# Two causal-attention layers, each followed by a routed expert feed-forward network

A Trainium2 kernel in raw Bass, and a series of changes to it. Each change is traced through the code, then its result is given.

The kernel runs two layers over four batches: 16-head causal attention with position rows in the first layer and rotary tables in the second, then an expert feed-forward for the 1024 routed rows of one batch. The sync engine issues the plain DMAs, the tensor engine projects, scores and sums, the scalar engine does exponentials and PSUM copies, the vector engine does norms, row maxima and normalisation, and the pool engine splits maxima and scatters and gathers rows. Queries and keys are cut into bf16 parts that are stacked in four rotating slots, while `probs` has eight slots and `PROJECTIONS` fixes how projections and the first maxima interleave. Every cross-engine order is a hand-written semaphore count, many of them formed by `upto`, which adds batch and layer offsets to a count per head or tile.

## The inputs

The reference program's inputs, by name, type and shape:

~~~text
L0_attn_a_x: float32 [4, 2048, 256]
L0_attn_a_Wq: float32 [256, 256]
L0_attn_a_bq: float32 [256]
L0_attn_a_Wk: float32 [256, 256]
L0_attn_a_bk: float32 [256]
L0_attn_a_Wv: float32 [256, 256]
L0_attn_a_bv: float32 [256]
L0_attn_a_Wo: float32 [256, 256]
L0_attn_a_bo: float32 [256]
L0_attn_b_W_KQV: float32 [768, 256]
L0_attn_b_W_O: float32 [256, 256]
L0_ffn_scores: float32 [1024, 8]
L0_ffn_expert_weights: float32 [1024, 2]
L0_ffn_expert_indices: int32 [1024, 2]
L0_ffn_w1: float32 [8, 256, 1024]
L0_ffn_w2: float32 [8, 1024, 256]
L0_ffn_bias: float32 [256]
~~~

## The kernel

This version passes the check below. Parts that the changes do not touch are left out, as marked.

~~~python
from contextlib import ExitStack
import numpy as np
import concourse.bass as bass
from concourse import mybir
F32 = mybir.dt.float32
BF16 = mybir.dt.bfloat16
I32 = mybir.dt.int32
ALU = mybir.AluOpType
ACT = mybir.ActivationFunctionType
AX_X = mybir.AxisListType.X
P = 128
B, L, D = 4, 2048, 256
H, DH = 16, 16
KD = D // P
TT = L // P
QW = 512
NQ = L // QW
E, FF, TOPK = 8, 1024, 2
FT = 1024
NFT = FT // P
NF = FF // P
ET = 2 * P
ETILES = (FT * TOPK + E * (ET - 1)) // ET
assert ETILES % 2
J = NFT * TOPK
ROUTED = 2
EPS = 1e-5
MASKED = -1e30
LOWEST = -3.0e38
SLOTS = 4
GROUP = 4
NPART = 6
Q_PARTS = (0, 0, 0, 1, 1, 2)
K_PARTS = (0, 1, 2, 0, 1, 0)
POS = 12
UNITS = sum(4 * (qt + 1) for qt in range(NQ))
BLOCKS = sum(4 * (qt + 1) for qt in range(NQ))
LOADS = 2 * NPART
CONSTS = 16 * 13
BLOCK = [(qt, kb, max(0, P * (kb - 4 * qt))) for qt in reversed(range(NQ)) for kb in range(4 * qt + 4)]
UNIT = [(qb, kc, QW if kc < qt else P * (qb - 4 * qt + 1))
        for qt in reversed(range(NQ)) for qb in range(4 * qt, 4 * qt + 4) for kc in range(qt + 1)]
HI_UNITS = sum(1 for qb, _, _ in UNIT if qb >= TT // 2)
LO, HI = -1, -2
LO_STEP, HI_STEP = 5, 32
FIRST_LO = next(n for n, x in enumerate(BLOCK) if x[0] == 1)
def stream(with_next):
    return [([n] if with_next else []) + ([LO] if n == LO_STEP else []) +
            ([HI] if with_next and n == HI_STEP else []) for n in range(BLOCKS)]
FIRST_HI = 36
FIRST_STREAM = list(range(FIRST_HI)) + [HI] + list(range(FIRST_HI, UNITS))
ITEMS = UNITS + 2
MBANKS = 3
assert ITEMS % MBANKS == 0
LAST_GROUP = {3: 3, 6: 2, 8: 1, 9: 0}
FIRST_GROUP = {0: 3, 4: 2, 7: 1, 9: 0}
GROUPS = BLOCKS // 4
ROT = 8
PV_LAG = 6
SUM_STEP, TURN_STEP = 5, 7
ACC_STEP = {19: 3, 31: 2, 39: 1}
def steps_of(h):
    return [(0, n) for n in range(ROT, BLOCKS)] + [(1, n) for n in range(ROT)]
def projections():
    seq = [("q", u) for u in range(2 * NQ)] + [("v", t) for t in range(TT // 2)]
    rest = [x for i in range(TT // 2) for x in (("v", TT // 2 + i), ("q", 2 * NQ + i))]
    done = 0
    for i, x in enumerate(rest):
        seq.append(x)
        while done < len(FIRST_STREAM) * (i + 1) // len(rest):
            seq.append(("m", done))
            done += 1
    return seq
PROJECTIONS = projections()
JOBS = [x for x in PROJECTIONS if x[0] != "m"]
def build(nc, x_in, w_a, wo_a, bqk_a, bv_a, bo_a, w_b, wo_b, tri_in, ramp_in, cos_t, sin_t, q_pos, k_pos, ones_rows,
          ident_in, mask_in, sel_in, e_w, e_idx, w1, w2, fbias, out):
    x_a = nc.dram_tensor("x_after_a", (B * L, D), F32, kind="Internal").ap()
    x_raw = nc.dram_tensor("x_before_ffn", (B * FT, D), F32, kind="Internal").ap()
    xs = nc.dram_tensor("rows_by_expert", (ETILES * ET, D), F32, kind="Internal").ap()
    ys = nc.dram_tensor("ffn_by_expert", (ETILES * ET, D), F32, kind="Internal").ap()
    with ExitStack() as ctx:
        def sb(name, shape, dt=F32):
            return ctx.enter_context(nc.sbuf_tensor(name, shape, dt))
        def sem(name):
            return ctx.enter_context(nc.semaphore(name))
        xb = sb("xb", [P, TT, D])
        xn = sb("xn", [P, TT, D])
        xT_f = sb("xT", [P, KD * L])
        parts_f = sb("parts", [P, 12 * L // 2])
        stack_f = sb("stacks", [P, 2 * SLOTS * L // 2])
        v_all = sb("v_all", [P, TT, D])
        v_head = sb("v_head", [P, 2, TT, 2 * DH])
        probs = sb("probs", [P, 8, QW])
# ... lines 95 to 140 left out
        hid = parts_f[:, 0:NF * ET].rearrange("p (f n) -> p f n", f=NF)
        xs_sb, xsT, ys_sb = (parts_f[:, NF * ET + i * 4 * D:NF * ET + (i + 1) * 4 * D]
                             .rearrange("p (s c n) -> p s c n", s=2, c=2) for i in range(3))
        picked = v_all
        def part(proj, half, i):
            return parts[:, (half * 2 + proj) * 3 + i, :]
        def q_stack(s):
            return stacks[:, 2 * s, :]
        def k_stack(s):
            return stacks[:, 2 * s + 1, :]
        ps_s = ctx.enter_context(nc.psum_tensor("ps_s", [P, 3, QW], F32))
        ps_m = ctx.enter_context(nc.psum_tensor("ps_m", [P, MBANKS, QW], F32))
        ps_acc = ctx.enter_context(nc.psum_tensor("ps_acc", [P, QW], F32))
        ps_o = ctx.enter_context(nc.psum_tensor("ps_o", [P, QW], F32))
        c_ps = [ps_m[:, i, 0:P // 2].bitcast(BF16) for i in range(MBANKS)]
        def ring(i):
            return (ps_s[:, 0, :], ps_s[:, 1, :], ps_s[:, 2, :], ps_acc[:, :])[i % 4]
        y_bank = (ps_m[:, 2, 0:D], ps_o[:, 0:D])
        def s_bank(j, n):
            return (n + j) % 3, (1, 4, 4)[n] if j == 0 and n < 3 else 3
        passed = sem("passed")
        consts_in = sem("consts_in")
        weights_in = sem("weights_in")
        xb_in = sem("xb_in")
        xn_in = sem("xn_in")
        x_stored = sem("x_stored")
        ones_in = sem("ones_in")
        rope_in = sem("rope_in")
        q_scaled = sem("q_scaled")
        stack_in = [sem(f"stack_in{s}") for s in range(SLOTS)]
        rows_in = [[sem(f"rows_in{g}{s}") for s in range(SLOTS)] for g in range(2)]
        dve_step = sem("dve_step")
        pool_step = sem("pool_step")
        var_ready = sem("var_ready")
        sd_ready = sem("sd_ready")
        rstd_out = sem("rstd_out")
        xn_ready = sem("xn_ready")
# ... lines 178 to 227 left out
        c_row = (POS + 16 * NPART, 16 * NPART)
        assert H == TT == 4 * NQ
        def upto(per, ly, b16, n, more=0):
            return b16 * per + (per * (ly * B * H + n) + more)
        def item_count(ly, hb, h, at):
            if h is None:
                return upto(ITEMS, ly, hb, 0, at)
            return upto(ITEMS, ly, hb, h, len(FIRST_STREAM) + at)
        def turned(ly, b16, n):
            return b16 + (ly * B * TT + n)
        def item_at(more, n):
            return sum(len(x) for x in stream(more)[:n])
        def freed(ly, b16, kind, i):
            return ((res_out, rotated)[ly] if kind == "q" else v_ready,
                    b16 + (i + 1 if ly and kind == "q" else ly * B * TT + i + 1))
        block = ctx.enter_context(nc.Block())
        @block.sync
        def _(sp):
            for dst, src in ((identf[:, :], ident_in[0]), (identb[:, :], ident_in[1]), (mask[:, :], mask_in[0]), (early[:, :], mask_in[1]),
                             (sel[:, :], sel_in), (bv_bc, bv_a), (bo_bc, bo_a), (fb_bc[:, :], fbias),
                             (bqk[:, :, :], bqk_a), (tri, tri_in), (ramp, ramp_in),
                             (ewt[:, :, :], e_w.rearrange("(t p) k -> p t k", p=P)),
                             (eix[:, :, :], e_idx.rearrange("(t p) k -> p t k", p=P))):
                sp.dma_start(dst, src).then_inc(consts_in, 16)
            sp.dma_start(xn[:, :, :], x_in.rearrange("(b t p) d -> p b t d", p=P, t=TT)[:, 0, :, :]).then_inc(xn_in, 16)
            def weights(ly):
                w, w_o = ((w_a, wo_a), (w_b, wo_b))[ly]
                n = w.shape[1]
                sp.dma_start(wqkv[:, :, 0:n], w.rearrange("(k p) n -> p k n", p=P)).then_inc(weights_in, 16)
                sp.dma_start(wo[:, :, :], w_o.rearrange("(k p) n -> p k n", p=P)).then_inc(weights_in, 16)
            def ones_rows_of_k(ly):
                for s in range(SLOTS):
                    sp.dma_start(k_stack(s)[c_row[ly]:c_row[ly] + 3, :], ones_rows).then_inc(ones_in, 16)
            weights(0)
            def load_stack(ly, b16, h):
                s = h % SLOTS
                half, r = h // 8, 16 * (h % 8)
                sp.wait_ge(stack_free, upto(1, ly, b16, h, 1))
                sp.sem_inc(passed, 1)
                if h % 8 == 0:
                    sp.wait_ge(qk_split, upto(1, ly, b16, 8 * half + 8))
                for stack, source, proj in ((q_stack(s), Q_PARTS, 0), (k_stack(s), K_PARTS, 1)):
                    for g, i in enumerate(source):
                        to = prod_row[ly] + 16 * g
                        sp.dma_start(stack[to:to + 16, :], part(proj, half, i)[r:r + 16, :]).then_inc(stack_in[s], 16)
                if ly == 0:
                    sp.dma_start(q_stack(s)[0:POS, :], q_pos[h]).then_inc(stack_in[s], 16)
                    sp.dma_start(k_stack(s)[0:POS, :], k_pos[h]).then_inc(stack_in[s], 16)
            def load_rows(ly, b16, h, g):
                s = h % SLOTS
                first = (TT // 2 * P, 0)[g]
                if g:
                    before = item_count(ly, b16, h, LO_STEP + 1 if h + 1 < H else 0)
                elif h == 0:
                    before = item_count(ly, b16, None, FIRST_HI)
                else:
                    before = item_count(ly, b16, h - 1, HI_STEP + 2)
                sp.wait_ge(item_used, before + 1)
                for i in range(3):
                    row = q_stack(s)[c_row[ly] + i:c_row[ly] + i + 1, first:first + TT // 2 * P]
                    sp.dma_start(row, crow[TT // 2 * i:TT // 2 * (i + 1), g, :]).then_inc(rows_in[g][s], 16)
            def rows_of(x, b, n=TT):
                return x.rearrange("(b t p) d -> p b t d", p=P, t=n)[:, bass.ds(b, 1), :, :]\
                    .rearrange("p o t d -> p (o t) d")
            sp.wait_ge(pool_step, 3)
            for i in range(2):
                rows = slice(i * (ETILES * ET // 2), (i + 1) * (ETILES * ET // 2))
                sp.dma_start(xs[rows, :].rearrange("(p t) d -> p t d", p=P), v_all[:, 0:ETILES * ET // 2 // P, :])\
                    .then_inc(xs_zeroed, 16)
            for dst, src in ((cosb[:, :], cos_t), (sinb[:, :], sin_t)):
                sp.dma_start(dst, src).then_inc(rope_in, 16)
            def expert(i):
                return sp.value_load(expert_of[0:1, bass.ds(i, 1)], min_val=0, max_val=E - 1)
            def expert_w1(i, s):
                sp.dma_start(w1_sb[:, s, :, :], w1[bass.ds(expert(i), 1), :, :]
                             .rearrange("o (k p) f -> p (o k) f", p=P)).then_inc(ew_in[s], 16)
            def expert_w2(i, s):
                sp.dma_start(w2_sb[:, s, :, :], w2[bass.ds(expert(i), 1), :, :]
                             .rearrange("o (f p) d -> p (o f) d", p=P)).then_inc(ew_in[s], 16)
            def slots(x, i):
                return x.rearrange("(i c p) d -> p i c d", p=P, c=2)[:, bass.ds(i, 1), :, :]\
                    .rearrange("p o c d -> p (o c) d")
            def store_ys(ly, i, s):
                sp.wait_ge(ys_out, 2 * i + (ly * 2 * ETILES + 3))
                sp.sem_inc(passed, 1)
                sp.dma_start(slots(ys, i), ys_sb[:, s, :, :]).then_inc(ys_stored[s], 16)
            stored = 32 * B + 16
            def batch(ly, b, last):
                b16 = b * TT
                x_from = (x_in, x_a)[ly]
                for h in range(3):
                    load_stack(ly, b16, h)
                load_rows(ly, b16, 0, 0)
                load_rows(ly, b16, 0, 1)
                sp.wait_ge(x_stored, b * 32 + (ly * stored + 1))
                sp.sem_inc(passed, 1)
                sp.dma_start(xb[:, :, :], rows_of(x_from, b)).then_inc(xb_in, 16)
                sp.wait_ge(xn_turned, turned(ly, b16, TT))
                sp.sem_inc(passed, 1)
                if last:
                    sp.dma_start(xn[:, 0:NFT, :], rows_of(x_raw, ROUTED, NFT)).then_inc(xn_in, 16)
                else:
                    sp.dma_start(xn[:, :, :], rows_of(x_from, b + 1)).then_inc(xn_in, 16)
                for h in range(H):
                    if h + 3 < H:
                        load_stack(ly, b16, h + 3)
                    if h + 1 < H:
                        load_rows(ly, b16, h + 1, 0)
                        load_rows(ly, b16, h + 1, 1)
                if last:
                    sp.wait_ge(table_ready, 2)
                    for k in range(SLOTS):
                        sp.wait_ge(stack_free, upto(1, ly, b16, H - SLOTS + k + 1, SLOTS))
                        (expert_w1, expert_w2)[k // 2](k % 2, k % 2)
                sp.wait_ge((x_ready, y_added)[ly], upto(1, ly, b16, TT))
                sp.sem_inc(passed, 1)
                sp.dma_start(rows_of(x_raw, b, NFT), xb[:, 0:NFT, :]).then_inc(x_stored, 16)
                sp.wait_ge(x_staged, upto(1, ly, b16, TT))
                sp.sem_inc(passed, 1)
                sp.dma_start(rows_of((x_a, out)[ly], b), staged).then_inc(x_stored, 16)
            for ly in range(2):
                ones_rows_of_k(ly)
                with sp.Fori(0, B - 1) as b:
                    batch(ly, b, False)
                batch(ly, B - 1, True)
                for s in range(2):
                    if s == 0:
                        sp.wait_ge(xs_scattered, (ly + 1) * 16 * J)
                    sp.dma_start(xs_sb[:, s, :, :], slots(xs, s)).then_inc(xs_in[s], 16)
                sp.wait_ge(x_stored, ly * stored + 32 * B + 1)
                sp.dma_start(xb[:, 0:NFT, :], rows_of(x_raw, ROUTED, NFT)).then_inc(xb_in, 16)
                if ly == 0:
                    sp.dma_start(xn[:, :, :], rows_of(x_a, 0)).then_inc(xn_in, 16)
                    weights(1)
                def next_tile(i, s):
                    sp.wait_ge(fy_mm, 2 * i + (ly * 2 * ETILES - 2))
                    sp.sem_inc(passed, 1)
                    sp.dma_start(xs_sb[:, s, :, :], slots(xs, i)).then_inc(xs_in[s], 16)
                    expert_w1(i, s)
                    expert_w2(i, s)
                    store_ys(ly, i - 2, s)
                with sp.Fori(1, ETILES // 2) as ip:
                    for s in range(2):
                        next_tile(2 * ip + s, s)
                next_tile(ETILES - 1, 0)
                store_ys(ly, ETILES - 2, 1)
                store_ys(ly, ETILES - 1, 0)
                sp.wait_ge(ffn_out, (ly + 1) * NFT)
                to = (x_a, out)[ly][ROUTED * L:ROUTED * L + FT, :].rearrange("(t p) d -> p t d", p=P)
                sp.dma_start(to, xb[:, 0:NFT, :]).then_inc(x_stored, 16)
            sp.wait_ge(x_stored, 2 * stored + 1)
        @block.gpsimd
        def _(pool):
            pool.memset(v_head[:, :, :, :], 1.0).then_inc(pool_step, 1)
            pool.memset(zeros[:, :], 0.0).then_inc(pool_step, 1)
            pool.memset(v_all[:, :, :], 0.0).then_inc(pool_step, 1)
            pool.wait_ge(pool_step, 3)
            steps = 3
            per_group = 3
            def copy_v_head(slot, h):
                pool.sem_inc(passed, 1)
                pool.tensor_copy(v_head[:, slot, :, 0:DH], v_all[:, :, bass.ds(DH * h, DH)])\
                    .then_inc(v_head_ready, 1)
            def split_max(ly, hb, h, g):
                cols = (slice(TT // 2, TT), slice(0, TT // 2))[g]
                pool.wait_ge(m_ready, upto(2, ly, hb, h, g + 1))
                pool.sem_inc(passed, 1)
                pool.tensor_copy(cpart[:, g, 0, :], negmax[:, cols]).then_inc(pool_step, 1)
                pool.wait_ge(pool_step, upto(2 * per_group, ly, hb, h, steps + g * per_group + 1))
                pool.tensor_tensor(cres[:, g, :], negmax[:, cols], cpart[:, g, 0, :], ALU.subtract)\
                    .then_inc(pool_step, 1)
                pool.wait_ge(pool_step, upto(2 * per_group, ly, hb, h, steps + g * per_group + 2))
                pool.sem_inc(passed, 1)
                pool.tensor_copy(cpart[:, g, 1, :], cres[:, g, :]).then_inc(pool_step, 1)
                pool.wait_ge(pool_step, upto(2 * per_group, ly, hb, h, steps + g * per_group + 3))
                pool.tensor_tensor(cpart[:, g, 2, :], cres[:, g, :], cpart[:, g, 1, :], ALU.subtract)\
                    .then_inc(c_ready, 1)
            def head(ly, hb, h, slot, col_head):
                split_max(ly, hb, h, 0)
                split_max(ly, hb, h, 1)
                copy_v_head(slot, col_head)
            def batch(ly, b, last):
                b16 = b * TT
                for u in range(4 * NQ):
                    if ly:
                        pool.wait_ge(rotated, b16 + (u + 1))
                        if u >= 2:
                            pool.wait_ge(res_out, upto(1, ly, b16, u - 1))
                        pool.tensor_tensor(qf[:, u % 2, :], rot1[:, u % 2, :], rot2[:, u % 2, :], ALU.add)\
                            .then_inc(roped, 1)
                    else:
                        half, proj, n = u // 8, u // 4 % 2, u % 4
                        p2, p3 = (part(proj, half, i)[:, n * QW:(n + 1) * QW] for i in (1, 2))
                        pool.wait_ge(part2_out, upto(1, ly, b16, u + 1))
                        pool.tensor_tensor(p3, res[:, u % 2, :], p2, ALU.subtract).then_inc(qk_split, 1)
                    if u == 13:
                        split_max(ly, b16, 0, 0)
                pool.wait_ge(v_ready, upto(1, ly, b16, TT))
                copy_v_head(0, 0)
                split_max(ly, b16, 0, 1)
                with pool.Fori(0, (H - 2) // 2) as i:
                    hb = b16 + 2 * i
                    for j in range(2):
                        head(ly, hb, j + 1, (j + 1) % 2, 2 * i + j + 1)
                head(ly, b16, H - 1, (H - 1) % 2, H - 1)
                if last:
                    pool.wait_ge(table_ready, 2)
                    pool.wait_ge(xs_zeroed, 32)
                    pool.wait_ge(xn_ready, (ly + 1) * (B + 1) * TT)
                    for j in range(J):
                        pool.indirect_dma_start(xs[:, :], bass.IndirectOffsetOnAxis(ap=slot_of[:, j:j + 1], axis=0),
                                                xn[:, j // TOPK, :], None).then_inc(xs_scattered, 16)
                for t in range(TT):
                    pool.wait_ge((x_ready, y_added)[ly], upto(1, ly, b16, t + 1))
                    pool.tensor_tensor(staged[:, t, :], xb[:, t, :], fb_bc[:, :], ALU.add).then_inc(x_staged, 1)
            for ly in range(2):
# ... lines 444 to 448 left out
                for j in range(J):
                    j = j % NFT * TOPK + j // NFT
                    pool.indirect_dma_start(picked[:, j, :], None, ys[:, :],
                                            bass.IndirectOffsetOnAxis(ap=slot_of[:, j:j + 1], axis=0))\
                        .then_inc(picked_in[j % TOPK], 16)
        @block.scalar
        def _(act):
            def turn_out(ly, b16, n):
                for t in range(n):
                    act.wait_ge(xn_turned, turned(ly, b16, t + 1))
                    act.activation(xT[:, :, t * P:(t + 1) * P],
                                   ps_m[:, t % MBANKS, 0:D].rearrange("p (k n) -> p k n", k=KD), ACT.Copy)\
                        .then_inc(xT_ready, 1)
            def std(norm):
                act.wait_ge(var_ready, norm + 1)
                act.activation(sd[:, :], vpe[:, :], ACT.Sqrt).then_inc(sd_ready, 1)
            def acc_evac(ly, hb, h, qt):
                act.wait_ge(pv_mm, upto(GROUPS, ly, hb, h, {3: 4, 2: 7, 1: 9, 0: 10}[qt]))
                if qt == NQ - 1:
                    act.wait_ge(sum_mm, upto(1, ly, hb, h, 1))
                act.activation(acc_sb[:, qt, :], ps_acc[:, :], ACT.Copy).then_inc(acc_out, 1)
            def exp_block(ly, hb, h, j, n, opening):
                qt, kb, q0 = BLOCK[n]
                act.wait_ge(s_mm, upto(BLOCKS, ly, hb, h, n + 1))
                if not opening or n >= 8:
                    act.wait_ge(pv_mm, upto(GROUPS, ly, hb, h, n // 4 - 1))
                act.activation(probs[:, n % 8, 0:QW - q0], ps_s[:, s_bank(j, n)[0], q0:QW], ACT.Exp)\
                    .then_inc(exp_done, 1)
            def head(ly, hb, h, j, more, after):
                for dh, n in steps_of(h):
                    if not dh or more:
                        exp_block(ly, hb, h + dh, (j + dh) % GROUP, n, False)
                    if not dh and n in ACC_STEP:
                        acc_evac(ly, hb, h, ACC_STEP[n])
                    if not more and not dh and n == 28:
                        std(after)
                    if dh and n == 3:
                        acc_evac(ly, hb, h, 0)
                    if dh and n == SUM_STEP + 1:
                        act.wait_ge(sum_mm, upto(1, ly, hb, h, 2))
                        act.activation(osum[:, :], ps_o[:, :], ACT.Copy).then_inc(sum_out, 1)
            def place(u, i):
                half, proj, n = u // 8, u // 4 % 2, u % 4
                return part(proj, half, i)[:, n * QW:(n + 1) * QW]
            def part1(ly, b16, u):
                half, proj = u // 8, u // 4 % 2
                if u == 2 * NQ:
                    act.wait_ge(x_stored, b16 * 2 + (ly * (32 * B + 16) + 1))
                if ly == 0:
                    act.wait_ge(qk_mm, upto(1, ly, b16, u + 1))
                    act.activation(place(u, 0), ring(JOBS.index(("q", u))), ACT.Identity,
                                   bias=bqk[:, proj, half:half + 1]).then_inc(part1_out, 1)
                else:
                    act.wait_ge(roped, b16 + (u + 1))
                    act.activation(place(u, 0), qf[:, u % 2, :], ACT.Copy).then_inc(part1_out, 1)
            def part2(ly, b16, u):
                act.wait_ge(res_out, upto(1, ly, b16, u + 1))
                act.activation(place(u, 1), res[:, u % 2, :], ACT.Copy).then_inc(part2_out, 1)
            act.wait_ge(consts_in, CONSTS)
            act.activation(bqk[:, 0, :], bqk[:, 0, :], ACT.Copy, scale=DH ** -0.5).then_inc(q_scaled, 1)
            for ly in range(2):
                act.wait_ge(weights_in, 32 * (ly + 1))
# ... lines 511 to 552 left out
                def turn_slots(i, s):
                    act.wait_ge(xs_turned, i + (ly * ETILES + 1))
                    act.activation(xsT[:, s, :, :], ps_m[:, s, :].rearrange("p (k n) -> p k n", k=KD), ACT.Copy)\
                        .then_inc(xsT_ready, 1)
                def hidden(i, s, more):
                    for f in range(NF):
                        act.wait_ge(h_mm, i * NF + (ly * ETILES * NF + f + 1))
                        act.activation(hid[:, f, :], ring(f)[:, 0:ET], ACT.Gelu).then_inc(gelu_out, 1)
                    if more:
                        turn_slots(i + 1, 1 - s)
# ... lines 563 to 568 left out
        def _(pe):
            pe.wait_ge(consts_in, CONSTS)
            pe.wait_ge(pool_step, 2)
            pe.sem_inc(stack_free, SLOTS)
            for done in (acc_out, sum_mm, o_norm, x_stored, ys_out):
# ... lines 574 to 581 left out
            def turn_xn(ly, b16, n):
                for t in range(n):
                    pe.wait_ge(xn_ready, b16 + (ly * (B + 1) * TT + t + 1))
                    if t >= MBANKS:
                        pe.wait_ge(xT_ready, turned(ly, b16, t - MBANKS + 1))
                    for k in range(KD):
                        mm = pe.transpose(ps_m[:, t % MBANKS, k * P:(k + 1) * P], xn[:, t, k * P:(k + 1) * P],
                                          identf[:, :])
                    mm.then_inc(xn_turned, 1)
# ... lines 591 to 612 left out
            def item(ly, hb, h, at, what, slot):
# ... lines 614 to 629 left out
                pe.matmul(ps_m[:, bank, 0:w], q_stack(slot)[0:rows, qb * P:(qb + 1) * P],
                          k_stack(slot)[0:rows, kc * QW:kc * QW + w], start=True, stop=True).then_inc(item_mm, 1)
            def stack_count(ly, hb, h, slot):
                per_a, per_b = 16 * (LOADS + 2), 16 * LOADS
                per = (per_a, per_b)[ly]
                before = per_a * B * (H // SLOTS) if ly else 0
                return hb * (per // SLOTS) + (before + per // SLOTS * (h - slot) + per)
            def rows_count(ly, hb, h, slot):
                per = 16 * 3
                return hb * (per // SLOTS) + per // SLOTS * (ly * B * H + h - slot + SLOTS)
            def scores(ly, hb, h, n, slot, opening):
                qt, kb, q0 = BLOCK[n]
                rows = c_row[ly] + 3
# ... lines 643 to 655 left out
            def times_v(ly, hb, h, g, slot):
                fresh = g in FIRST_GROUP
                if fresh:
                    pe.wait_ge(acc_out, upto(NQ, ly, hb, h, NQ - FIRST_GROUP[g]))
                if g == GROUPS - 1:
                    pe.matmul(ps_acc[:, :], zeros[0:P // 2, :], q_stack(slot)[0:P // 2, 0:QW], start=True, stop=False,
                              skip_group_check=True).then_inc(stack_free, 1)
                    fresh = False
                pe.wait_ge(exp_done, upto(BLOCKS, ly, hb, h, 4 * g + 4))
# ... lines 665 to 677 left out
            def sum_up(ly, hb, h):
                pe.wait_ge(acc_out, upto(NQ, ly, hb, h, NQ + 1))
                pe.wait_ge(o_norm, upto(1, ly, hb, h, 1))
                for qt in range(NQ):
                    mm = pe.matmul(ps_o[32 * qt:32 * qt + 32, :], sel[:, :], acc_sb[:, qt, :], start=True, stop=True)
                mm.then_inc(sum_mm, 1)
            def turn_sum(ly, hb, h):
                pe.wait_ge(sum_out, upto(1, ly, hb, h, 1))
                for c in range(4):
                    mm = pe.transpose(ps_o[:, c * P:(c + 1) * P], osum[:, c * P:(c + 1) * P], identf[:, :])
                mm.then_inc(o_mm, 1)
            def one_block(ly, hb, h, n, slot, more, opening):
                scores(ly, hb, h, n, slot, opening)
                at = item_at(more, n)
                for what in stream(more)[n]:
                    item(ly, hb, h, at, what, (slot + 1) % SLOTS)
                    at += 1
                if n >= PV_LAG and (n - PV_LAG) % 4 == 0:
                    times_v(ly, hb, h, (n - PV_LAG) // 4, slot)
# ... lines 697 to 709 left out
            for ly in range(2):
                pe.wait_ge(weights_in, 32 * (ly + 1))
                pe.wait_ge(q_scaled, (2, 4)[ly])
                pe.wait_ge(ones_in, 16 * SLOTS * (ly + 1))
                with pe.Fori(0, B) as b:
                    b16 = b * TT
# ... lines 716 to 723 left out
                    pe.wait_ge(v_ready, upto(1, ly, b16, TT))
                    pe.wait_ge(*freed(ly, b16, "q", 4 * NQ - 1))
                    for n in range(ROT):
                        one_block(ly, b16, 0, n, 0, True, True)
# ... lines 728 to 752 left out
                def turn_slots(i, s):
                    pe.wait_ge(xs_in[s], (i - s) * 8 + (ly * 16 * ((ETILES + 1 - s) // 2) + 16))
                    for k in range(KD):
                        for c in range(2):
                            mm = pe.transpose(ps_m[:, s, k * ET + c * P:k * ET + (c + 1) * P],
                                              xs_sb[:, s, c, k * P:(k + 1) * P], identf[:, :])
                    mm.then_inc(xs_turned, 1)
# ... lines 760 to 786 left out
        def _(dve):
            dve.memset(part_max[:, :, :], LOWEST).then_inc(dve_step, 1)
            dve.wait_ge(consts_in, CONSTS)
            count = 1
            def done(ins):
                nonlocal count
                ins.then_inc(dve_step, 1)
                count += 1
                dve.wait_ge(dve_step, count)
# ... lines 796 to 826 left out
            done(dve.tensor_scalar(expert_f, expert_f, float(E - 1), 1.0, ALU.min, ALU.mult))
            dve.tensor_copy(expert_of[:, :], expert_f).then_inc(table_ready, 1)
            dve.wait_ge(table_ready, 2)
            setup_steps = count
            ln_steps = 6
            def norm(nth):
                def base(k):
                    return nth * ln_steps + (setup_steps + k)
                dve.wait_ge(xn_in, nth * 16 + 16)
                for t in range(TT):
                    mm = dve.bn_stats(stats[:, t, :], xn[:, t, :])
                mm.then_inc(dve_step, 1)
                dve.wait_ge(dve_step, base(1))
                dve.sem_inc(passed, 1)
                for t in range(TT):
                    mm = dve.bn_aggr(mv[:, t, :], stats[:, t, :])
                mm.then_inc(dve_step, 1)
                dve.wait_ge(dve_step, base(2))
                dve.tensor_scalar_add(vpe[:, :], mv[:, :, 1], EPS).then_inc(var_ready, 1)
                dve.wait_ge(sd_ready, nth + 1)
                dve.reciprocal(r0[:, :], sd[:, :]).then_inc(dve_step, 1)
                dve.wait_ge(dve_step, base(3))
                dve.tensor_tensor(r1[:, :], r0[:, :], r0[:, :], ALU.mult).then_inc(dve_step, 1)
                dve.wait_ge(dve_step, base(4))
                dve.tensor_tensor(r1[:, :], r1[:, :], vpe[:, :], ALU.mult).then_inc(dve_step, 1)
                dve.wait_ge(dve_step, base(5))
                dve.tensor_scalar(r1[:, :], r1[:, :], -0.5, 1.5, ALU.mult, ALU.add).then_inc(dve_step, 1)
                dve.wait_ge(dve_step, base(6))
                dve.tensor_tensor(rstd[:, :], r0[:, :], r1[:, :], ALU.mult).then_inc(rstd_out, 1)
                dve.wait_ge(rstd_out, nth + 1)
                for t in range(TT):
                    dve.tensor_scalar(xn[:, t, :], xn[:, t, :], mv[:, t, 0:1], rstd[:, t:t + 1],
                                      ALU.subtract, ALU.mult).then_inc(xn_ready, 1)
            def use_item(ly, hb, h, at, what):
                before = item_count(ly, hb, h, at)
                bank = (len(FIRST_STREAM) * (h is not None) + at) % MBANKS
                dve.wait_ge(item_mm, before + 1)
                if what in (LO, HI):
                    g = (1, 0)[what == HI]
                    dve.tensor_copy(crow[:, g, :], c_ps[bank][0:3 * TT // 2, :]).then_inc(item_used, 1)
                    return
                qb, kc, w = UNIT[what]
                if kc == qb // 4:
                    dve.sem_inc(passed, 1)
                    dve.tensor_tensor_reduce(ps_m[:, bank, 0:w], ps_m[:, bank, 0:w], mask[:, QW - w:QW], 1.0, LOWEST,
                                             ALU.add, ALU.max, part_max[:, qb, kc:kc + 1]).then_inc(item_used, 1)
                else:
                    dve.reduce_max(part_max[:, qb, kc:kc + 1], ps_m[:, bank, 0:w], AX_X).then_inc(item_used, 1)
                if what + 1 in (HI_UNITS, UNITS):
                    g = (HI_UNITS, UNITS).index(what + 1)
                    cols = (slice(TT // 2, TT), slice(0, TT // 2))[g]
                    dve.wait_ge(item_used, before + 1)
                    dve.tensor_reduce(negmax[:, cols], part_max[:, cols, :], AX_X, ALU.max, negate=True)\
                        .then_inc(m_ready, 1)
            def beside(ly, hb, h, more, n):
                at = item_at(more, n)
                for what in stream(more)[n]:
                    use_item(ly, hb, h, at, what)
                    at += 1
            def normalise(ly, hb, h, col):
                o = ps_o[:, :].rearrange("p (c q d) -> p q c d", c=4, q=NQ)
                dve.wait_ge(o_mm, upto(1, ly, hb, h, 1))
                dve.reciprocal(recip[:, :, :], o[:, :, :, DH]).then_inc(recip_out, 1)
                dve.wait_ge(recip_out, upto(1, ly, hb, h, 1))
                dve.tensor_tensor(oh[:, :, bass.ds(col, DH)].rearrange("p (q c) d -> p q c d", c=4), o[:, :, :, 0:DH],
                                  recip[:, :, :].rearrange("p q (c o) -> p q c o", o=1).broadcast_to([P, NQ, 4, DH]),
                                  ALU.mult).then_inc(o_norm, 1)
# ... lines 894 to 904 left out
            def rotate(b16, u):
                n = u % 4
                cols = slice(n * QW, (n + 1) * QW)
                job = JOBS.index(("q", u))
                dve.wait_ge(qk_mm, upto(1, 1, b16, u + 1))
                if u >= 2:
                    dve.wait_ge(roped, b16 + (u - 1))
                dve.tensor_tensor(rot1[:, u % 2, :], ring(2 * job), cosb[:, cols], ALU.mult)
                dve.tensor_tensor(rot2[:, u % 2, :], ring(2 * job + 1), sinb[:, cols], ALU.mult).then_inc(rotated, 1)
            def place(u, i):
                half, proj, n = u // 8, u // 4 % 2, u % 4
                return part(proj, half, i)[:, n * QW:(n + 1) * QW]
            def rest(ly, b16, u):
                half, proj = u // 8, u // 4 % 2
                dve.wait_ge(part1_out, upto(1, ly, b16, u + 1))
                if u >= 2:
                    dve.wait_ge(qk_split, upto(1, ly, b16, u - 1))
                if ly == 0:
                    dve.scalar_tensor_tensor(out=res[:, u % 2, :], in0=ring(JOBS.index(("q", u))),
                                             scalar=bqk[:, proj, half:half + 1], in1=place(u, 0),
                                             op0=ALU.add, op1=ALU.subtract).then_inc(res_out, 1)
                else:
                    dve.tensor_tensor(res[:, u % 2, :], qf[:, u % 2, :], place(u, 0), ALU.subtract)\
                        .then_inc(res_out, 1)
            def part3(b16, u):
                dve.wait_ge(part2_out, upto(1, 1, b16, u + 1))
                dve.tensor_tensor(place(u, 2), res[:, u % 2, :], place(u, 1), ALU.subtract).then_inc(qk_split, 1)
            norm(0)
            for ly in range(2):
                if ly:
                    dve.wait_ge(rope_in, 32)
                with dve.Fori(0, B) as b:
                    b16 = b * TT
                    for kind, i in PROJECTIONS:
                        if kind == "m":
                            use_item(ly, b16, None, i, FIRST_STREAM[i])
                        elif kind == "v" and ly == 0:
                            if i == 0:
                                dve.wait_ge(xs_zeroed, 32)
                            dve.wait_ge(v_mm, upto(1, ly, b16, i + 1))
                            dve.tensor_tensor(v_all[:, i, :], ring(JOBS.index((kind, i)))[:, 0:D], bv_bc, ALU.add)\
                                .then_inc(v_ready, 1)
                        elif kind == "q" and ly == 0:
                            rest(ly, b16, i)
                        elif kind == "q":
                            rotate(b16, i)
                            if i % 8 >= 1:
                                rest(ly, b16, i - 1)
                            if i % 8 >= 2:
                                part3(b16, i - 2)
                            if i % 8 == 7:
                                part3(b16, i - 1)
                                rest(ly, b16, i)
                                part3(b16, i)
                    for n in range(ROT):
                        beside(ly, b16, 0, True, n)
                    with dve.Fori(0, H // GROUP - 1) as i:
# ... lines 962 to 981 left out
                def ys_tile(i, s):
                    for c in range(2):
                        dve.wait_ge(fy_mm, 2 * i + (ly * 2 * ETILES + c + 1))
                        if c == 0:
                            dve.wait_ge(ys_stored[s], (i - s) * 8 + (ly * 16 * ((ETILES + 1 - s) // 2) + 16))
                        dve.tensor_copy(ys_sb[:, s, c, :], y_bank[c]).then_inc(ys_out, 1)
# ... lines 988 to 998 left out
def kernel(**inputs):
# ... lines 1000 to 1020 left out
    for _ in range(3):
        s = rest.astype(bf)
        cut.append(s.astype(np.float32))
        rest = (rest - cut[-1]).astype(np.float32)
    q_pos = np.zeros((H, POS, L), np.float32)
    k_pos = np.zeros((H, POS, L), np.float32)
    for i in range(3):
        for u, p in enumerate((pos // P * P, pos % P)):
# ... lines 1029 to 1031 left out
            k_pos[:, 4 * i + 2 * u + 1] = p
    eye = np.eye(P, dtype=np.float32)
    r, c = np.arange(P)[:, None], np.arange(P)[None, :]
    mask = np.zeros((P, QW), np.float32)
    mask[:, QW - P:] = np.where(c > r, MASKED, 0.0)
    early = np.where(r > c, MASKED, 0.0)
    sel = np.zeros((P, 2 * DH), np.float32)
    for q in range(4):
        for d in range(DH + 1):
            sel[2 * DH * q + d, d] = 1.0
    def rows(v):
        return np.ascontiguousarray(np.broadcast_to(v[None, :], (P, D)))
    arrays = {
        "x_in": x, "w_a": w_a, "wo_a": g["L0_attn_a_Wo"].T, "bqk_a": bqk, "bv_a": rows(g["L0_attn_a_bv"]),
        "bo_a": rows(g["L0_attn_a_bo"]), "w_b": w_b, "wo_b": g["L0_attn_b_W_O"].T, "cos_t": cos_t, "sin_t": sin_t,
        "q_pos": q_pos.astype(bf), "k_pos": k_pos.astype(bf), "ones_rows": np.ones((3, L), bf),
        "ident_f": eye, "ident_b": eye.astype(bf), "late_keys": mask.astype(bf), "early_queries": early.astype(bf),
        "sel_in": sel,
        "tri_in": np.triu(eye * 0 + 1, 1).astype(np.float32),
        "ramp_in": np.ascontiguousarray(np.broadcast_to(np.arange(ETILES, dtype=np.float32), (P, ETILES))),
        "e_w": g["L0_ffn_expert_weights"], "e_idx": g["L0_ffn_expert_indices"],
        "w1": g["L0_ffn_w1"], "w2": g["L0_ffn_w2"], "fbias": rows(g["L0_ffn_bias"]),
    }
    nc = bacc.Bacc("TRN2", target_bir_lowering=False, num_devices=1)
    aps, maps = {}, {}
    for name, a in arrays.items():
        a = np.ascontiguousarray(a)
        maps[name + "_dram"] = a
        aps[name] = nc.dram_tensor(name + "_dram", a.shape, mybir.dt.from_np(a.dtype), kind="ExternalInput").ap()
    aps["ident_in"] = (aps.pop("ident_f"), aps.pop("ident_b"))
    aps["mask_in"] = (aps.pop("late_keys"), aps.pop("early_queries"))
    aps["out"] = nc.dram_tensor("out_dram", (B * L, D), F32, kind="ExternalOutput").ap()
    build(nc, **aps)
    res = run(nc, [maps], core_ids=[0])
    return np.roll(res.results[0]["out_dram"].reshape(B, L, D), -ROUTED, axis=0)
~~~

## The check

Each version is built for the chip and then run in the instruction-level simulator with its race detector on. The run must end, and the outputs must be finite and agree with the reference within bounds. A version can fail by a data race (a PSUM bank conflict among them), a semaphore race, a deadlock, NaN or inf, wrong values, a read of memory that it has not written, or a refusal by the build. The simulator fills memory that was never written with NaN and refuses most reads of bytes that still belong to an earlier tile.

## Change 1, to the kernel above

~~~diff
--- before.py
+++ after.py
@@ -470,7 +470,7 @@
             def exp_block(ly, hb, h, j, n, opening):
                 qt, kb, q0 = BLOCK[n]
                 act.wait_ge(s_mm, upto(BLOCKS, ly, hb, h, n + 1))
-                if not opening or n >= 8:
+                if not opening:
                     act.wait_ge(pv_mm, upto(GROUPS, ly, hb, h, n // 4 - 1))
                 act.activation(probs[:, n % 8, 0:QW - q0], ps_s[:, s_bank(j, n)[0], q0:QW], ACT.Exp)\
                     .then_inc(exp_done, 1)
@@ -931,8 +931,6 @@
                 dve.tensor_tensor(place(u, 2), res[:, u % 2, :], place(u, 1), ALU.subtract).then_inc(qk_split, 1)
             norm(0)
             for ly in range(2):
-                if ly:
-                    dve.wait_ge(rope_in, 32)
                 with dve.Fori(0, B) as b:
                     b16 = b * TT
                     for kind, i in PROJECTIONS:
~~~

The change makes `exp_block` skip its `pv_mm` wait for every opening block and removes the vector engine's wait on `rope_in` before the second layer. Two things are to be checked: whether `cosb` and `sinb` are ordered after their loads by the time `rotate` reads them, and whether no opening block rewrites a slot of `probs` that `times_v` has still to read.

The sync engine issues the loads of `cosb` and `sinb` before its layer loop, and `weights(1)` later on the same queue. All four DMAs span 128 partitions and use all 16 DMA engines. The Trainium skill's page "DMA: Bandwidth & Descriptors" states that an engine's semaphore increment lands only after every earlier write from that engine. So `weights_in` at 64 means that both tables have landed. The tensor engine passes `pe.wait_ge(weights_in, 32 * (ly + 1))` before any projection of the second layer, and `rotate` first waits for `qk_mm` at `upto(1, 1, b16, u + 1)`, 65 for the first, beyond the first layer's 64. The tables are ordered.

`head` passes `opening` as `False`, and `steps_of` leaves only blocks 0 to `ROT` - 1 = 7 of head 0 to the opening. There `n >= 8` was never true, so the same waits are issued. The eight blocks use eight different slots `n % 8`. Reads of those slots for an earlier head are matmuls issued ahead of the opening's `scores`. Matmuls complete in program order, so the `s_mm` wait covers them.

Verdict: it passes the check.

Result: the version passed the check.

## Change 2, on top of change 1

~~~diff
--- before.py
+++ after.py
@@ -55,15 +55,17 @@
 LAST_GROUP = {3: 3, 6: 2, 8: 1, 9: 0}
 FIRST_GROUP = {0: 3, 4: 2, 7: 1, 9: 0}
 GROUPS = BLOCKS // 4
-ROT = 8
+ROT = 9
 PV_LAG = 6
-SUM_STEP, TURN_STEP = 5, 7
+SUM_STEP, TURN_STEP = 6, 8
 ACC_STEP = {19: 3, 31: 2, 39: 1}
 def steps_of(h):
     return [(0, n) for n in range(ROT, BLOCKS)] + [(1, n) for n in range(ROT)]
 def projections():
-    seq = [("q", u) for u in range(2 * NQ)] + [("v", t) for t in range(TT // 2)]
-    rest = [x for i in range(TT // 2) for x in (("v", TT // 2 + i), ("q", 2 * NQ + i))]
+    early_v = 10
+    seq = [("q", u) for u in range(2 * NQ)] + [("v", t) for t in range(early_v)] + [("q", 2 * NQ)]
+    rest = [("q", 2 * NQ + 1 + i // 2) if i % 2 else ("v", early_v + i // 2) for i in range(2 * (TT - early_v))]
+    rest.append(("q", 4 * NQ - 1))
     done = 0
     for i, x in enumerate(rest):
         seq.append(x)
@@ -380,7 +382,7 @@
         def _(pool):
             pool.memset(v_head[:, :, :, :], 1.0).then_inc(pool_step, 1)
             pool.memset(zeros[:, :], 0.0).then_inc(pool_step, 1)
-            pool.memset(v_all[:, :, :], 0.0).then_inc(pool_step, 1)
+            pool.memset(xT_f[:, :], 0.0).then_inc(pool_step, 1)
             pool.wait_ge(pool_step, 3)
             steps = 3
             per_group = 3
@@ -931,6 +933,8 @@
                 dve.tensor_tensor(place(u, 2), res[:, u % 2, :], place(u, 1), ALU.subtract).then_inc(qk_split, 1)
             norm(0)
             for ly in range(2):
+                if ly:
+                    dve.wait_ge(rope_in, 32)
                 with dve.Fori(0, B) as b:
                     b16 = b * TT
                     for kind, i in PROJECTIONS:
@@ -1043,8 +1047,7 @@
         "x_in": x, "w_a": w_a, "wo_a": g["L0_attn_a_Wo"].T, "bqk_a": bqk, "bv_a": rows(g["L0_attn_a_bv"]),
         "bo_a": rows(g["L0_attn_a_bo"]), "w_b": w_b, "wo_b": g["L0_attn_b_W_O"].T, "cos_t": cos_t, "sin_t": sin_t,
         "q_pos": q_pos.astype(bf), "k_pos": k_pos.astype(bf), "ones_rows": np.ones((3, L), bf),
-        "ident_f": eye, "ident_b": eye.astype(bf), "late_keys": mask.astype(bf), "early_queries": early.astype(bf),
-        "sel_in": sel,
+        "ident_f": eye, "ident_b": eye.astype(bf), "late_keys": mask.astype(bf), "early_queries": early.astype(bf), "sel_in": sel,
         "tri_in": np.triu(eye * 0 + 1, 1).astype(np.float32),
         "ramp_in": np.ascontiguousarray(np.broadcast_to(np.arange(ETILES, dtype=np.float32), (P, ETILES))),
         "e_w": g["L0_ffn_expert_weights"], "e_idx": g["L0_ffn_expert_indices"],
~~~

The change sets `ROT` to 9, shifts two steps, reorders `projections`, moves a memset from `v_all` to `xT_f` and restores the `rope_in` wait. Two things are to be checked: whether the opening `exp_block` at step 8 is ordered after `times_v` has read slot 0 of `probs`, and whether `v_all` holds zeros when the sync engine copies it into `xs`.

`ROT` at 9 makes block 8 an opening block, and `exp_block` in the version it starts from waits only for `s_mm` there. Block 8 writes slot 8 % 8 = 0. On the tensor engine `one_block` calls `scores`, the items, then `times_v`; group 0, blocks 0 to 3, comes at `n` = `PV_LAG` = 6, ahead of the scores of block 8. The Trainium skill's page "TensorE: Matmul & The Clock Gate" states that matmuls complete in program order, so `s_mm` for block 8 follows the read of slot 0. This place holds.

The pool engine's three memsets now fill `v_head`, `zeros` and `xT_f`, and `pool_step` still reaches 3. The sync engine passes `sp.wait_ge(pool_step, 3)` and reads `v_all[:, 0:ETILES * ET // 2 // P, :]`, 15 of the 16 tiles. The vector engine's first `v` job would write `v_all`, but it stands at `dve.wait_ge(xs_zeroed, 32)`, which these two DMAs raise.

So `v_all` has never been written when the first DMA reads it. The zeros lie in `xT_f`, which the DMAs do not touch, and the simulator refuses the read as uninitialized.

Verdict: it reads memory that it has not written, or goes out of bounds.

Result: the version read memory that it had not written, or went out of bounds.

~~~text
RuntimeError: Attempt to read data for sbuf tensor v_all (id: 11) accessed memory that's uninitialized
~~~

## Change 3, to the kernel above

~~~diff
--- before.py
+++ after.py
@@ -55,15 +55,17 @@
 LAST_GROUP = {3: 3, 6: 2, 8: 1, 9: 0}
 FIRST_GROUP = {0: 3, 4: 2, 7: 1, 9: 0}
 GROUPS = BLOCKS // 4
-ROT = 8
+ROT = 9
 PV_LAG = 6
-SUM_STEP, TURN_STEP = 5, 7
+SUM_STEP, TURN_STEP = 6, 8
 ACC_STEP = {19: 3, 31: 2, 39: 1}
 def steps_of(h):
     return [(0, n) for n in range(ROT, BLOCKS)] + [(1, n) for n in range(ROT)]
 def projections():
-    seq = [("q", u) for u in range(2 * NQ)] + [("v", t) for t in range(TT // 2)]
-    rest = [x for i in range(TT // 2) for x in (("v", TT // 2 + i), ("q", 2 * NQ + i))]
+    early_v = 10
+    seq = [("q", u) for u in range(2 * NQ)] + [("v", t) for t in range(early_v)] + [("q", 2 * NQ)]
+    rest = [("q", 2 * NQ + 1 + i // 2) if i % 2 else ("v", early_v + i // 2) for i in range(2 * (TT - early_v))]
+    rest.append(("q", 4 * NQ - 1))
     done = 0
     for i, x in enumerate(rest):
         seq.append(x)
@@ -346,7 +348,9 @@
                 sp.sem_inc(passed, 1)
                 sp.dma_start(rows_of((x_a, out)[ly], b), staged).then_inc(x_stored, 16)
             for ly in range(2):
-                ones_rows_of_k(ly)
+                weights(ly)
+                if ly == 0:
+                    sp.dma_start(xn[:, :, :], rows_of(x_in, 0)).then_inc(xn_in, 16)
                 with sp.Fori(0, B - 1) as b:
                     batch(ly, b, False)
                 batch(ly, B - 1, True)
@@ -358,7 +362,6 @@
                 sp.dma_start(xb[:, 0:NFT, :], rows_of(x_raw, ROUTED, NFT)).then_inc(xb_in, 16)
                 if ly == 0:
                     sp.dma_start(xn[:, :, :], rows_of(x_a, 0)).then_inc(xn_in, 16)
-                    weights(1)
                 def next_tile(i, s):
                     sp.wait_ge(fy_mm, 2 * i + (ly * 2 * ETILES - 2))
                     sp.sem_inc(passed, 1)
@@ -1045,8 +1048,7 @@
         "x_in": x, "w_a": w_a, "wo_a": g["L0_attn_a_Wo"].T, "bqk_a": bqk, "bv_a": rows(g["L0_attn_a_bv"]),
         "bo_a": rows(g["L0_attn_a_bo"]), "w_b": w_b, "wo_b": g["L0_attn_b_W_O"].T, "cos_t": cos_t, "sin_t": sin_t,
         "q_pos": q_pos.astype(bf), "k_pos": k_pos.astype(bf), "ones_rows": np.ones((3, L), bf),
-        "ident_f": eye, "ident_b": eye.astype(bf), "late_keys": mask.astype(bf), "early_queries": early.astype(bf),
-        "sel_in": sel,
+        "ident_f": eye, "ident_b": eye.astype(bf), "late_keys": mask.astype(bf), "early_queries": early.astype(bf), "sel_in": sel,
         "tri_in": np.triu(eye * 0 + 1, 1).astype(np.float32),
         "ramp_in": np.ascontiguousarray(np.broadcast_to(np.arange(ETILES, dtype=np.float32), (P, ETILES))),
         "e_w": g["L0_ffn_expert_weights"], "e_idx": g["L0_ffn_expert_indices"],
~~~

The change sets `ROT` to 9, reorders `projections`, replaces the call of `ones_rows_of_k` with `weights(ly)`, adds a load of `xn` and drops `weights(1)`. Two things are to be checked: whether `ones_in` still reaches the counts the tensor engine waits for, and whether the counts waited for on `weights_in` and `xn_in` still mark the loads each wait needs.

`ones_rows_of_k` keeps its definition and loses its call in the layer loop, and `weights` raises only `weights_in`. `ones_in` stays at 0, while the tensor engine waits for `16 * SLOTS * (ly + 1)` = 64. That is a hang, but it shows only once every other engine has run dry.

`weights(0)` still stands above `load_stack`, and `weights(ly)` with `ly` 0 repeats it. Both write `wqkv[:, :, 0:n]` from `w_a` on the sync engine's queue. Between them sync waits for `pool_step` and never for `weights_in`. The Trainium skill's page "DMA: Bandwidth & Descriptors" states that descriptors of one queue start in order, but a later one may finish its write before an earlier one. The two writes of `wqkv` are unordered, a data race met as soon as the second is issued.

The second load of `xn` follows it with the same fault, and the counts slip: `weights_in` reaches 64 and `xn_in` 32 within the first layer's own loads. The two `wqkv` copies carry the same bytes, so that pair alone would not harm a chip; the missing `ones_in` would hang it.

Verdict: it fails with a data race.

Result: the version failed with a data race.

~~~text
RaceCondition: Single-core race (core 0)
WRITE(wqkv) without proper synchronization with prior op WRITE(wqkv) that updates weights_in to 16, but this WRITE only waited on weights_in >= 0. Both are SDMA packets (numbered per (queue, engine) ring, over the whole run, in the order their producers registered them): prior is packets on HWDGE queue of SP (qSPDynamicHW) engines 0,1,2,3,4,5,6,7,8,9,10,11,12,13,14,15 (#14 on engine 0); current is packets on HWDGE queue of SP (qSPDynamicHW) engines 0,1,2,3,4,5,6,7,8,9,10,11,12,13,14,15 (#20 on engine 0): same ring (engine 0), but no packet from #14 up to (not including) #20 carries DMB or WB,  [cut]
[cut]
~~~

## Change 4, to the kernel above

~~~diff
--- before.py
+++ after.py
@@ -55,15 +55,17 @@
 LAST_GROUP = {3: 3, 6: 2, 8: 1, 9: 0}
 FIRST_GROUP = {0: 3, 4: 2, 7: 1, 9: 0}
 GROUPS = BLOCKS // 4
-ROT = 8
+ROT = 9
 PV_LAG = 6
-SUM_STEP, TURN_STEP = 5, 7
+SUM_STEP, TURN_STEP = 6, 8
 ACC_STEP = {19: 3, 31: 2, 39: 1}
 def steps_of(h):
     return [(0, n) for n in range(ROT, BLOCKS)] + [(1, n) for n in range(ROT)]
 def projections():
-    seq = [("q", u) for u in range(2 * NQ)] + [("v", t) for t in range(TT // 2)]
-    rest = [x for i in range(TT // 2) for x in (("v", TT // 2 + i), ("q", 2 * NQ + i))]
+    early_v = 10
+    seq = [("q", u) for u in range(2 * NQ)] + [("v", t) for t in range(early_v)] + [("q", 2 * NQ)]
+    rest = [("q", 2 * NQ + 1 + i // 2) if i % 2 else ("v", early_v + i // 2) for i in range(2 * (TT - early_v))]
+    rest.append(("q", 4 * NQ - 1))
     done = 0
     for i, x in enumerate(rest):
         seq.append(x)
@@ -1045,8 +1047,7 @@
         "x_in": x, "w_a": w_a, "wo_a": g["L0_attn_a_Wo"].T, "bqk_a": bqk, "bv_a": rows(g["L0_attn_a_bv"]),
         "bo_a": rows(g["L0_attn_a_bo"]), "w_b": w_b, "wo_b": g["L0_attn_b_W_O"].T, "cos_t": cos_t, "sin_t": sin_t,
         "q_pos": q_pos.astype(bf), "k_pos": k_pos.astype(bf), "ones_rows": np.ones((3, L), bf),
-        "ident_f": eye, "ident_b": eye.astype(bf), "late_keys": mask.astype(bf), "early_queries": early.astype(bf),
-        "sel_in": sel,
+        "ident_f": eye, "ident_b": eye.astype(bf), "late_keys": mask.astype(bf), "early_queries": early.astype(bf), "sel_in": sel,
         "tri_in": np.triu(eye * 0 + 1, 1).astype(np.float32),
         "ramp_in": np.ascontiguousarray(np.broadcast_to(np.arange(ETILES, dtype=np.float32), (P, ETILES))),
         "e_w": g["L0_ffn_expert_weights"], "e_idx": g["L0_ffn_expert_indices"],
~~~

The change raises `ROT` to 9, moves `SUM_STEP` and `TURN_STEP` one step later and reorders `projections` so that ten `v` jobs come early. Two things are to be checked: whether the `HI` item in `PROJECTIONS` follows all the work that `split_max` at `u == 13` waits for, and whether the opening `exp_block` at step 8 waits before rewriting slot 0 of `probs`.

`split_max` at `u == 13` waits for `m_ready`, which the vector engine raises after unit `HI_UNITS` - 1 = 27. `rest` now has 13 jobs, from `v10`, `q9` to `v15`, `q14`, `q15`, and job `i` is followed by stream entries up to 41 * (i + 1) // 13. Entry 27 falls after `v14` (i = 8, count 28), ahead of `q13` (i = 9). `HI` is entry 36 and falls after `q14` (i = 11, count 37). The pool engine needs the vector engine's work through `q13` to reach `u == 13`, and unit 27 to pass `split_max`. Both precede `HI` in the vector engine's order, and `q14`, whose matmuls the scalar engine waits for ahead of `part2` of `q13` in the first layer, precedes it in the tensor engine's, so no circle forms.

Block 8 of the opening meets `if not opening or n >= 8`, so it waits for `pv_mm` with `n // 4 - 1` = 1, group 0, which covers blocks 0 to 3 and slot 0. `one_block` issues that group at `n` = 6, and `times_v` waits there for four `exp_done` counts, none from block 8. `SUM_STEP + 1` = 7 and `TURN_STEP` = 8 still lie below `ROT` = 9. The rewrite of slot 0 is ordered and the wait can be met.

Verdict: it passes the check.

Result: the version passed the check.

## Change 5, on top of change 1

~~~diff
--- before.py
+++ after.py
@@ -36,7 +36,7 @@
 UNITS = sum(4 * (qt + 1) for qt in range(NQ))
 BLOCKS = sum(4 * (qt + 1) for qt in range(NQ))
 LOADS = 2 * NPART
-CONSTS = 16 * 13
+CONSTS = 16 * 15
 BLOCK = [(qt, kb, max(0, P * (kb - 4 * qt))) for qt in reversed(range(NQ)) for kb in range(4 * qt + 4)]
 UNIT = [(qb, kc, QW if kc < qt else P * (qb - 4 * qt + 1))
         for qt in reversed(range(NQ)) for qb in range(4 * qt, 4 * qt + 4) for kc in range(qt + 1)]
@@ -165,7 +165,6 @@
         xn_in = sem("xn_in")
         x_stored = sem("x_stored")
         ones_in = sem("ones_in")
-        rope_in = sem("rope_in")
         q_scaled = sem("q_scaled")
         stack_in = [sem(f"stack_in{s}") for s in range(SLOTS)]
         rows_in = [[sem(f"rows_in{g}{s}") for s in range(SLOTS)] for g in range(2)]
@@ -245,20 +244,17 @@
         def _(sp):
             for dst, src in ((identf[:, :], ident_in[0]), (identb[:, :], ident_in[1]), (mask[:, :], mask_in[0]), (early[:, :], mask_in[1]),
                              (sel[:, :], sel_in), (bv_bc, bv_a), (bo_bc, bo_a), (fb_bc[:, :], fbias),
-                             (bqk[:, :, :], bqk_a), (tri, tri_in), (ramp, ramp_in),
+                             (bqk[:, :, :], bqk_a), (tri, tri_in), (ramp, ramp_in), (cosb[:, :], cos_t), (sinb[:, :], sin_t),
                              (ewt[:, :, :], e_w.rearrange("(t p) k -> p t k", p=P)),
                              (eix[:, :, :], e_idx.rearrange("(t p) k -> p t k", p=P))):
                 sp.dma_start(dst, src).then_inc(consts_in, 16)
-            sp.dma_start(xn[:, :, :], x_in.rearrange("(b t p) d -> p b t d", p=P, t=TT)[:, 0, :, :]).then_inc(xn_in, 16)
             def weights(ly):
                 w, w_o = ((w_a, wo_a), (w_b, wo_b))[ly]
                 n = w.shape[1]
                 sp.dma_start(wqkv[:, :, 0:n], w.rearrange("(k p) n -> p k n", p=P)).then_inc(weights_in, 16)
                 sp.dma_start(wo[:, :, :], w_o.rearrange("(k p) n -> p k n", p=P)).then_inc(weights_in, 16)
-            def ones_rows_of_k(ly):
                 for s in range(SLOTS):
                     sp.dma_start(k_stack(s)[c_row[ly]:c_row[ly] + 3, :], ones_rows).then_inc(ones_in, 16)
-            weights(0)
             def load_stack(ly, b16, h):
                 s = h % SLOTS
                 half, r = h // 8, 16 * (h % 8)
@@ -292,17 +288,13 @@
             sp.wait_ge(pool_step, 3)
             for i in range(2):
                 rows = slice(i * (ETILES * ET // 2), (i + 1) * (ETILES * ET // 2))
-                sp.dma_start(xs[rows, :].rearrange("(p t) d -> p t d", p=P), v_all[:, 0:ETILES * ET // 2 // P, :])\
+                sp.dma_start(xs[rows, :].rearrange("(p t) d -> p (t d)", p=P), xT_f[:, 0:ETILES * ET // 2 // P * D])\
                     .then_inc(xs_zeroed, 16)
-            for dst, src in ((cosb[:, :], cos_t), (sinb[:, :], sin_t)):
-                sp.dma_start(dst, src).then_inc(rope_in, 16)
-            def expert(i):
-                return sp.value_load(expert_of[0:1, bass.ds(i, 1)], min_val=0, max_val=E - 1)
-            def expert_w1(i, s):
-                sp.dma_start(w1_sb[:, s, :, :], w1[bass.ds(expert(i), 1), :, :]
+            def expert_weights(i, s):
+                e = sp.value_load(expert_of[0:1, bass.ds(i, 1)], min_val=0, max_val=E - 1)
+                sp.dma_start(w1_sb[:, s, :, :], w1[bass.ds(e, 1), :, :]
                              .rearrange("o (k p) f -> p (o k) f", p=P)).then_inc(ew_in[s], 16)
-            def expert_w2(i, s):
-                sp.dma_start(w2_sb[:, s, :, :], w2[bass.ds(expert(i), 1), :, :]
+                sp.dma_start(w2_sb[:, s, :, :], w2[bass.ds(e, 1), :, :]
                              .rearrange("o (f p) d -> p (o f) d", p=P)).then_inc(ew_in[s], 16)
             def slots(x, i):
                 return x.rearrange("(i c p) d -> p i c d", p=P, c=2)[:, bass.ds(i, 1), :, :]\
@@ -335,10 +327,10 @@
                         load_rows(ly, b16, h + 1, 0)
                         load_rows(ly, b16, h + 1, 1)
                 if last:
+                    sp.wait_ge(stack_free, upto(1, ly, b16, H, SLOTS))
                     sp.wait_ge(table_ready, 2)
-                    for k in range(SLOTS):
-                        sp.wait_ge(stack_free, upto(1, ly, b16, H - SLOTS + k + 1, SLOTS))
-                        (expert_w1, expert_w2)[k // 2](k % 2, k % 2)
+                    expert_weights(0, 0)
+                    expert_weights(1, 1)
                 sp.wait_ge((x_ready, y_added)[ly], upto(1, ly, b16, TT))
                 sp.sem_inc(passed, 1)
                 sp.dma_start(rows_of(x_raw, b, NFT), xb[:, 0:NFT, :]).then_inc(x_stored, 16)
@@ -346,7 +338,9 @@
                 sp.sem_inc(passed, 1)
                 sp.dma_start(rows_of((x_a, out)[ly], b), staged).then_inc(x_stored, 16)
             for ly in range(2):
-                ones_rows_of_k(ly)
+                weights(ly)
+                if ly == 0:
+                    sp.dma_start(xn[:, :, :], rows_of(x_in, 0)).then_inc(xn_in, 16)
                 with sp.Fori(0, B - 1) as b:
                     batch(ly, b, False)
                 batch(ly, B - 1, True)
@@ -358,13 +352,11 @@
                 sp.dma_start(xb[:, 0:NFT, :], rows_of(x_raw, ROUTED, NFT)).then_inc(xb_in, 16)
                 if ly == 0:
                     sp.dma_start(xn[:, :, :], rows_of(x_a, 0)).then_inc(xn_in, 16)
-                    weights(1)
                 def next_tile(i, s):
                     sp.wait_ge(fy_mm, 2 * i + (ly * 2 * ETILES - 2))
                     sp.sem_inc(passed, 1)
                     sp.dma_start(xs_sb[:, s, :, :], slots(xs, i)).then_inc(xs_in[s], 16)
-                    expert_w1(i, s)
-                    expert_w2(i, s)
+                    expert_weights(i, s)
                     store_ys(ly, i - 2, s)
                 with sp.Fori(1, ETILES // 2) as ip:
                     for s in range(2):
@@ -375,12 +367,12 @@
                 sp.wait_ge(ffn_out, (ly + 1) * NFT)
                 to = (x_a, out)[ly][ROUTED * L:ROUTED * L + FT, :].rearrange("(t p) d -> p t d", p=P)
                 sp.dma_start(to, xb[:, 0:NFT, :]).then_inc(x_stored, 16)
-            sp.wait_ge(x_stored, 2 * stored + 1)
+                sp.wait_ge(x_stored, (ly + 1) * stored + 1)
         @block.gpsimd
         def _(pool):
             pool.memset(v_head[:, :, :, :], 1.0).then_inc(pool_step, 1)
             pool.memset(zeros[:, :], 0.0).then_inc(pool_step, 1)
-            pool.memset(v_all[:, :, :], 0.0).then_inc(pool_step, 1)
+            pool.memset(xT_f[:, :], 0.0).then_inc(pool_step, 1)
             pool.wait_ge(pool_step, 3)
             steps = 3
             per_group = 3
~~~

The change loads `cosb` and `sinb` under `consts_in`, zeroes `xs` from `xT_f`, merges the expert loads and moves the loads of weights, ones rows and `xn`. Two things are to be checked: whether `xT_f` keeps its zeros until both `xs_zeroed` DMAs have read it, and whether each moved load is ordered against the other users of its destination.

The pool engine's third memset zeroes `xT_f`; the sync engine passes `sp.wait_ge(pool_step, 3)` and issues two DMAs that read columns 0 to 3839. Behind them come `weights(0)` and the `xn` load, which spans 128 partitions and all 16 DMA engines. Each engine's increment lands only after that engine's earlier writes, so `xn_in` at 16 means the zeros were read and stored. `norm(0)` waits for it and raises `xn_ready`; `turn_xn` waits for that and raises `xn_turned`; `turn_out`, the next writer of `xT`, waits for that. The zeros last.

The constant list has 15 DMAs, 240 in all, and the vector engine passes that wait before `rotate`. Each `weights(ly)` call adds 32 to `weights_in` and 4 * 16 to `ones_in`, matching `32 * (ly + 1)` and `16 * SLOTS * (ly + 1)`. `weights(1)` follows the waits for `ffn_out` at 8 and `x_stored` at 144 + 1, which count output tiles and stores that come after the first layer's projections, heads and expert tiles. The expert loads wait for `stack_free` at 48 + 16 + 4 = 68, all 64 heads. Each destination is free.

Verdict: it passes the check.

Result: the version passed the check.

## Change 6, on top of change 5

~~~diff
--- before.py
+++ after.py
@@ -55,15 +55,17 @@
 LAST_GROUP = {3: 3, 6: 2, 8: 1, 9: 0}
 FIRST_GROUP = {0: 3, 4: 2, 7: 1, 9: 0}
 GROUPS = BLOCKS // 4
-ROT = 8
+ROT = 9
 PV_LAG = 6
-SUM_STEP, TURN_STEP = 5, 7
+SUM_STEP, TURN_STEP = 6, 8
 ACC_STEP = {19: 3, 31: 2, 39: 1}
 def steps_of(h):
     return [(0, n) for n in range(ROT, BLOCKS)] + [(1, n) for n in range(ROT)]
 def projections():
-    seq = [("q", u) for u in range(2 * NQ)] + [("v", t) for t in range(TT // 2)]
-    rest = [x for i in range(TT // 2) for x in (("v", TT // 2 + i), ("q", 2 * NQ + i))]
+    early_v = 10
+    seq = [("q", u) for u in range(2 * NQ)] + [("v", t) for t in range(early_v)] + [("q", 2 * NQ)]
+    rest = [("q", 2 * NQ + 1 + i // 2) if i % 2 else ("v", early_v + i // 2) for i in range(2 * (TT - early_v))]
+    rest.append(("q", 4 * NQ - 1))
     done = 0
     for i, x in enumerate(rest):
         seq.append(x)
@@ -929,8 +931,6 @@
                         if kind == "m":
                             use_item(ly, b16, None, i, FIRST_STREAM[i])
                         elif kind == "v" and ly == 0:
-                            if i == 0:
-                                dve.wait_ge(xs_zeroed, 32)
                             dve.wait_ge(v_mm, upto(1, ly, b16, i + 1))
                             dve.tensor_tensor(v_all[:, i, :], ring(JOBS.index((kind, i)))[:, 0:D], bv_bc, ALU.add)\
                                 .then_inc(v_ready, 1)
@@ -1035,8 +1035,7 @@
         "x_in": x, "w_a": w_a, "wo_a": g["L0_attn_a_Wo"].T, "bqk_a": bqk, "bv_a": rows(g["L0_attn_a_bv"]),
         "bo_a": rows(g["L0_attn_a_bo"]), "w_b": w_b, "wo_b": g["L0_attn_b_W_O"].T, "cos_t": cos_t, "sin_t": sin_t,
         "q_pos": q_pos.astype(bf), "k_pos": k_pos.astype(bf), "ones_rows": np.ones((3, L), bf),
-        "ident_f": eye, "ident_b": eye.astype(bf), "late_keys": mask.astype(bf), "early_queries": early.astype(bf),
-        "sel_in": sel,
+        "ident_f": eye, "ident_b": eye.astype(bf), "late_keys": mask.astype(bf), "early_queries": early.astype(bf), "sel_in": sel,
         "tri_in": np.triu(eye * 0 + 1, 1).astype(np.float32),
         "ramp_in": np.ascontiguousarray(np.broadcast_to(np.arange(ETILES, dtype=np.float32), (P, ETILES))),
         "e_w": g["L0_ffn_expert_weights"], "e_idx": g["L0_ffn_expert_indices"],
~~~

The change sets `ROT` to 9, moves `SUM_STEP` and `TURN_STEP`, reorders `projections` and removes the vector engine's wait on `xs_zeroed`. Two things are to be checked: whether both `xs_zeroed` DMAs have read their source before any engine overwrites it, and whether the opening `exp_block` at step 8 is ordered after `times_v` has read slot 0 of `probs`.

In the version it starts from, both `xs_zeroed` DMAs read `xT_f`, not `v_all`, so the vector engine's `v` jobs write none of their source. The first engine to overwrite `xT_f` is the scalar engine in `turn_out`, behind `xn_turned`, `xn_ready` and `norm(0)`, which waits for `xn_in` at 16. The sync engine issues that `xn` load after the two DMAs, on the same queue and the same 16 DMA engines. An engine's increment lands only after its earlier writes, here the stores into `xs`, so the reads are over. The scatter into `xs` keeps its own `pool.wait_ge(xs_zeroed, 32)`.

Block 8 is now an opening block, and `if not opening:` gives it only the `s_mm` wait. `one_block` issues `times_v` group 0, which reads slots 0 to 3, at `n` = 6; the scores of block 8 come two blocks later. Matmuls complete in program order, so `s_mm` for block 8 follows the read of slot 0.

In the new `PROJECTIONS`, unit 27 follows `v14`, ahead of `q13`, and `HI`, entry 36, follows `q14`, so `split_max` at `u == 13` can finish first.

Verdict: it passes the check.

Result: the version passed the check.
